# A change to a kernel

A Trainium2 kernel in raw Bass. Each change is traced through the code before it is run; then its result is given, and at the end why.

## The inputs

From the reference program:

~~~python
kernel_name = 'mk_hybrid_d4_jaxref_r8_7088c0'
~~~

The reference program's inputs, by name, type and shape:

~~~text
L0_attn_a_x: float32 [4, 512, 128]
L0_attn_a_c_attn_w: float32 [384, 128]
L0_attn_a_c_attn_b: float32 [384]
L0_attn_a_q2l_w: float32 [32, 8]
L0_attn_a_q2l_b: float32 [32]
L0_attn_a_kv2l_w: float32 [32, 8]
L0_attn_a_kv2l_b: float32 [32]
L0_attn_a_l2o_w: float32 [8, 32]
L0_attn_a_l2o_b: float32 [8]
L0_attn_a_wqk_w: float32 [32, 32]
L0_attn_a_wqk_b: float32 [32]
L0_attn_a_cproj_w: float32 [128, 128]
L0_attn_a_cproj_b: float32 [128]
L0_attn_b_w_qkv: float32 [384, 128]
L0_attn_b_w_fc: float32 [128, 128]
L0_attn_b_b_fc: float32 [128]
L0_attn_b_gamma: float32 [128]
L0_attn_b_beta: float32 [128]
L0_ffn_Wg: float32 [128, 8]
L0_ffn_W1: float32 [8, 128, 176]
L0_ffn_W2: float32 [8, 128, 176]
L0_ffn_W3: float32 [8, 176, 128]
L0_ffn_Ws1: float32 [128, 352]
L0_ffn_Ws2: float32 [128, 352]
L0_ffn_Ws3: float32 [352, 128]
L1_attn_a_norm_w: float32 [128]
L1_attn_a_a: float32 [16, 64, 64]
L1_attn_a_b: float32 [16, 8, 64]
L1_attn_a_c: float32 [16, 64, 8]
L1_attn_a_skip: float32 [16, 8]
L1_attn_a_w_out: float32 [128, 128]
L1_attn_a_b_out: float32 [128]
L1_attn_b_Wqkv: float32 [384, 128]
L1_attn_b_bqkv: float32 [384]
L1_attn_b_Wproj: float32 [128, 128]
L1_attn_b_bproj: float32 [128]
L1_attn_b_scale: float32 []
L1_ffn_router_weight: float32 [16, 128]
L1_ffn_e_bias: float32 [16]
L1_ffn_gate_w: float32 [16, 64, 128]
L1_ffn_up_w: float32 [16, 64, 128]
L1_ffn_down_w: float32 [16, 128, 64]
L1_ffn_sh_gate_w: float32 [128, 128]
L1_ffn_sh_up_w: float32 [128, 128]
L1_ffn_sh_down_w: float32 [128, 128]
L2_attn_a_in_proj_w: float32 [512, 128]
L2_attn_a_conv_w: float32 [256, 4]
L2_attn_a_conv_b: float32 [256]
L2_attn_a_x_proj_w: float32 [96, 256]
L2_attn_a_dt_proj_w: float32 [256, 64]
L2_attn_a_dt_proj_b: float32 [256]
L2_attn_a_A_log: float32 [256, 16]
L2_attn_a_D: float32 [256]
L2_attn_a_out_proj_w: float32 [128, 256]
L2_attn_b_in_proj_w: float32 [512, 128]
L2_attn_b_conv_w: float32 [256, 4]
L2_attn_b_conv_b: float32 [256]
L2_attn_b_x1_proj_w: float32 [40, 256]
L2_attn_b_dt1_proj_w: float32 [256, 8]
L2_attn_b_dt1_proj_b: float32 [256]
L2_attn_b_A1_log: float32 [256, 16]
L2_attn_b_D1: float32 [256]
L2_attn_b_x2_proj_w: float32 [40, 256]
L2_attn_b_dt2_proj_w: float32 [256, 8]
L2_attn_b_dt2_proj_b: float32 [256]
L2_attn_b_A2_log: float32 [256, 16]
L2_attn_b_D2: float32 [256]
L2_attn_b_out_proj_w: float32 [128, 256]
L2_ffn_w1_w: float32 [512, 128]
L2_ffn_w1_s: float32 [512]
L2_ffn_w2_w: float32 [512, 128]
L2_ffn_w2_s: float32 [512]
L2_ffn_h1_w: float32 [512, 512]
L2_ffn_h1_s: float32 [512]
L2_ffn_h2_w: float32 [512, 512]
L2_ffn_h2_s: float32 [512]
L2_ffn_w3_w: float32 [128, 512]
L2_ffn_w3_s: float32 [128]
L3_attn_a_Wq: float32 [256, 128]
L3_attn_a_Wk: float32 [256, 128]
L3_attn_a_Wv: float32 [256, 128]
L3_attn_a_Wo: float32 [128, 256]
L3_attn_b_Wk: float32 [128, 128]
L3_attn_b_Wv: float32 [128, 128]
L3_attn_b_Wr: float32 [128, 128]
L3_attn_b_Wo: float32 [128, 128]
L3_attn_b_time_decay: float32 [128]
L3_attn_b_time_first: float32 [128]
L3_ffn_phi_w: float32 [2048, 128]
L3_ffn_phi_b: float32 [2048]
L3_ffn_expert_w: float32 [64, 128, 128]
L3_ffn_expert_b: float32 [64, 128]
~~~

## The kernel

This version passes the check below. Parts that the changes do not touch are left out, as marked.

~~~python
from contextlib import ExitStack, contextmanager
import numpy as np
import concourse.bass as bass
from concourse import mybir
F32 = mybir.dt.float32
BF16 = mybir.dt.bfloat16
F16 = mybir.dt.float16
U32 = mybir.dt.uint32
ALU = mybir.AluOpType
ACT = mybir.ActivationFunctionType
AX = mybir.AxisListType
P = 128
BATCH, TIME = 4, 512
TOKENS = BATCH * TIME
CHUNK = 512
CHUNKS = TOKENS // CHUNK
# ... lines 17 to 45 left out
def fixed(tensor, j):
    return tensor[:, j * CHUNK:(j + 1) * CHUNK]
class InnerNorm:
    SEMAPHORES = "n_centred n_squared n_var n_logged n_rstd n_normed"
    def __init__(self, g, sems, centre, var, sq, rstd, arrived=None):
        self.g, self.centre, self.var, self.sq, self.rstd, self.arrived = g, centre, var, sq, rstd, arrived
        self.centred, self.squared, self.var_ready, self.logged, self.rstd_ready, self.normed = sems
# ... lines 53 to 56 left out
        nc.tensor.matmul(self.centre[c], g.centre, fixed(g.resid, c), start=True, stop=True).then_inc(self.centred, 1)
# ... lines 58 to 92 left out
def latent_attention(g):
    nc, bank, w = g.nc, g.bank, g.w["l0a"]
    HEADS, HD, LAT, GROUPS, STEP = 16, 8, 32, 4, 4
    ITEMS = STEP * QT
    TURNS = CHUNKS * GROUPS
    RING, VALUES, FIRST = 12, 3, 1
    SCALE = LAT ** -0.5
    PARTS_DMA = 12 * 16
    MAXIMA = slice(96, 96 + 2 * STEP)
    with stage(g, InnerNorm.SEMAPHORES + " table_cast qkv_ready qkv_kept lat_ready turned roped qk_ready x_kept q1_kept k1_kept rest_ready k2_kept q2_kept low_kept "
# ... lines 103 to 136 left out
        def low(m):
            return bank[0] if m == 1 else bank[6]
        def high(m):
# ... lines 140 to 147 left out
        with nc.Block() as block:
# ... lines 149 to 326 left out
            def _(act):
                def keep_qkv(c):
                    for i in range(3):
                        act.wait_ge(qkv_ready, c * 3 + i + 1)
                        nc.scalar.activation(qkv[:, i, :], bank[6 + i % 2], ACT.Identity,
                                             bias=w["bqkv"][:, i:i + 1]).then_inc(qkv_kept, 1)
# ... lines 333 to 379 left out
                for i in range(TURNS * ITEMS):
# ... lines 381 to 385 left out
                    nc.scalar.activation(pt[:, i % RING, kt * P:CHUNK], bank[i % 2][:, kt * P:CHUNK], ACT.Exp,
                                         scale=SCALE).then_inc(exp_ready, 1)
# ... lines 388 to 449 left out
            def _(dve):
                def rope(i, m):
                    bias = ("q2l_b", "kv2l_b")[i]
# ... lines 453 to 591 left out
class TopTwoRouter:
    pack, squash, experts = "l0f", ACT.Copy, 8
    shared, routed, width = (11, 12, 13), tuple(range(11)), 176
    LAG, AHEAD, LOGITS_AT, SQUASH_AT, EXP_AT, TURN_AT, KEEP_AT = 15, 2, 1, 1, 5, 9, 9
# ... lines 596 to 613 left out
class GroupedRouter:
    pack, squash, experts = "l1f", ACT.Sigmoid, 16
    shared, routed, width = (8,), tuple(range(8)), 64
    LAG, AHEAD, LOGITS_AT, SQUASH_AT, EXP_AT, TURN_AT, KEEP_AT = 24, 2, 1, 1, None, 17, 17
    BESIDE = {n: (k + 1,) for k, n in enumerate((3, 6, 8, 9, 10, 12, 13, 14, 15, 17, 18, 19, 20, 21, 22))}
    SCALE, TINY = 2.5, 1e-20
# ... lines 620 to 657 left out
def gated_experts(g, router):
    nc, bank, w = g.nc, g.bank, g.w[router.pack]
# ... lines 660 to 663 left out
    RING, SLOTS, PIECES = LAG + 3, 12, 2 * 16
# ... lines 665 to 671 left out
    with stage(g, InnerNorm.SEMAPHORES + " gate_ready up_ready gated product_done weighed down_done resid_done cleared logit_ready "
# ... lines 673 to 677 left out
        gate = sb("f_gate", [P, 2, CHUNK])
# ... lines 679 to 696 left out
                    nc.tensor.matmul(bank[i % 2 * 2], w["gate"][:, m * P:(m + 1) * P], fixed(g.normed, c),
                                     start=True, stop=True).then_inc(gate_ready, 1)
                    if i >= 2:
                        pe.wait_ge(product_done, i - 1)
                    nc.tensor.matmul(bank[i % 2 * 2 + 1], w["up"][:, m * P:(m + 1) * P], fixed(g.normed, c),
                                     start=True, stop=True).then_inc(up_ready, 1)
# ... lines 703 to 813 left out
def plain_attention(g):
    nc, bank, w = g.nc, g.bank, g.w["l0b"]
    SCALE = P ** -0.5
    Q, K, V, H = bank[0], bank[1], bank[2], bank[3]
    with stage(g, InnerNorm.SEMAPHORES + " q_ready k_ready v_ready q_kept k_kept vsum_ready score_ready max_ready negated exp_ready "
# ... lines 819 to 837 left out
        rstd = sb("p_rstd", [P, CHUNK])
        t = sb("p_t", [P, CHUNK])
        with nc.Block() as block:
            @block.tensor
            def _(pe):
# ... lines 843 to 880 left out
                def centre(b):
# ... lines 882 to 887 left out
                def mean(b):
# ... lines 889 to 1003 left out
def recurrent_heads(g):
    nc, bank, w = g.nc, g.bank, g.w["l1a"]
# ... lines 1006 to 1008 left out
    BLOCKS, SPAN, RING = TIME // BLOCK, 128, 64
    RAISED, X_RAISED = 2.0 ** 15, 2.0 ** 12
    PRODUCTS = ((0, 0), (0, 1), (1, 0), (1, 1), (2, 0))
    ITEMS = PAIRS * len(PRODUCTS)
    with stage(g, InnerNorm.SEMAPHORES + " weights_bounded a1_kept a_split b_raised b1_kept b_rest b2_kept b_rest2 b3_kept b_spread "
# ... lines 1014 to 1037 left out
        with nc.Block() as block:
# ... lines 1039 to 1114 left out
            def _(act):
# ... lines 1116 to 1129 left out
                for i in range(TIME):
                    blk, s = divmod(i, BLOCK)
                    for grp in range(2):
                        if i:
                            act.wait_ge(drive[grp], i)
                        nc.scalar.activation(now[:, grp, :], columns_of(blk, grp)[:, s, :], ACT.Tanh,
                                             scale=RAISED ** -2).then_inc(state[grp], 1)
# ... lines 1137 to 1175 left out
            def _(dve):
# ... lines 1177 to 1181 left out
                def scale(j):
# ... lines 1183 to 1227 left out
def cumulative_attention(g):
    nc, bank, w = g.nc, g.bank, g.w["l1b"]
# ... lines 1230 to 1232 left out
    with stage(g, InnerNorm.SEMAPHORES + " set_up shifts_ready falls_ready proj_ready shifted lowered exp_ready v_kept raised_k raised_q kv_done ksum "
# ... lines 1234 to 1253 left out
        with nc.Block() as block:
# ... lines 1255 to 1298 left out
            def _(act):
# ... lines 1300 to 1308 left out
                def keep_values(b):
# ... lines 1310 to 1312 left out
                    nc.scalar.activation(v[:, b % 2, :], bank[HOME[b % 2][2]], ACT.Identity,
                                         bias=w["bqkv"][:, 2:3]).then_inc(v_kept, 1)
# ... lines 1315 to 1344 left out
                nc.vector.tensor_scalar(fall[:, :], w["scale"], -1.0, None, ALU.mult).then_inc(falls_ready, 1)
# ... lines 1346 to 1382 left out
def scans_and_dense(g):
    nc, bank = g.nc, g.bank
    one, two, ffn = g.w["l2a"], g.w["l2b"], g.w["l2f"]
# ... lines 1386 to 1392 stand in the diff
    D_RING, D_AHEAD = 5, 3
    FIRST = 3
    ORDER = (3, 0, 1, 2)
    HIDDEN, ROW = 6, 51
# ... lines 1397 to 1421 left out
    def rate_slot(t):
        return 23 + late(t) if prepares(t) else 9
# ... lines 1424 to 1435 left out
    def pre_rounds(t):
        found = {}
        if prepares(t):
            j = conv_job(t)
            found |= {("centre", j): 2 + late(t), ("mean", j): 4 + late(t), ("conv", j, 0): 8 + late(t), ("conv", j, 1): 11 + late(t),
                      ("parts", t + 1): 16 + late(t), ("rate", t + 1): rate_slot(t)}
        elif t + 1 < TURNS:
            found |= {("parts", t + 1): 0, ("rate", t + 1): 9}
            if conv_job(t) is not None:
                found |= {("conv", conv_job(t), 0): 16, ("conv", conv_job(t), 1): 21}
        if gate_job(t) is not None:
            found |= {("gate", gate_job(t), 0): 19, ("gate", gate_job(t), 1): 24}
# ... lines 1448 to 1450 left out
    pre_at = {name: k for k, name in enumerate([name for t in range(TURNS) for name in pre_rounds(t)] + [("out", JOBS - 1)])}
    def place(d, o):
        return DENSE_AT[d] + o + 4 * sum(p <= o for p in PAUSES[d])
    dense_slot = {place(d, o): (d, o) for d in range(HIDDEN) for o in range(ROW)}
# ... lines 1455 to 1474 stand in the diff
        skip = sb("s_skip", [P, 2, 2])
        through = sb("s_through", [P, 2, 2, P])
        u = sb("s_u", [P, U_RING, 2, CHUNK])
        z = sb("s_z", [P, Z_RING, 2, CHUNK])
        small = sb("s_small", [96, CHUNK])
        y = sb("s_y", [P, 2, CHUNK])
        delta = sb("s_delta", [P, 2, 2, CHUNK])
# ... lines 1482 to 1489 left out
        d_scale = sb("s_dscale", [P, CHUNK])[:, :]
        low = sb("s_low", [P, HID, CHUNK])
        high = sb("s_high", [P, HID, CHUNK])
        norm = InnerNorm(g, sems[:6], bank[4:8], bank[2:4], dbu[:, 0:4, 0, :], dbu[:, 0:4, 1, :])
        DECAYS = (bank[1], bank[4], bank[5], fourth[:, :])
        CONV = ((PRE, bank[1]), (bank[6], bank[7]))
        GATES = (bank[4], bank[5])
        RATES = (bank[1], bank[4])
        def u_there(eng, j):
            if j < 2:
                eng.wait_ge(conv_kept, 2 * j + 2)
            else:
                eng.wait_ge(u_ready, j - 1)
        def z_there_all(eng, j):
            if j == 0:
# ... lines 1505 to 1510 stand in the diff
            else:
                eng.wait_ge(dt_kept, 1)
        def b_there(eng, s):
            eng.wait_ge(b_in[s % B_RING], 16 * (s // B_RING + 1))
        def c_there(eng, s):
            eng.wait_ge(c_in[s % C_RING], 16 * (s // C_RING + 1))
        def c_used(eng, s):
            if by_vector(s):
                eng.wait_ge(term_vector, vector_steps(s) + 1)
            else:
                eng.wait_ge(term_pool, pool_steps(s) + 1)
# ... lines 1522 to 1529 left out
        def tail_tile(n, m):
            return high[:, m, :] if n == 0 else dbu[:, 2 + m // 2, m % 2, :]
        with nc.Block() as block:
            @block.tensor
            def _(pe):
# ... lines 1535 to 1540 left out
                def first_turn():
                    def rate(half):
                        nc.tensor.matmul(RATES[half], one["dtw0"][:, half * P:(half + 1) * P], small[0:64, :],
                                         start=True, stop=True).then_inc(lead_rate, 1)
                    pe.wait_ge(conv_kept, 2)
                    for half in range(2):
                        mm = nc.tensor.matmul(PRE[0:96, :], one["xall0"][:, half * 96:(half + 1) * 96], u[:, 0, half, :],
                                              start=(half == 0), stop=(half == 1))
                    mm.then_inc(parts_ready, 1)
                    pe.wait_ge(dt_kept, 1)
                    rate(0)
                    pe.wait_ge(z_kept, 1)
                    rate(1)
                def open_pre(name):
                    if pre_at[name]:
                        pe.wait_ge(pre_free, pre_at[name])
# ... lines 1557 to 1564 stand in the diff
                    open_pre(("parts", t))
                    u_there(pe, j)
                    if r:
                        pe.wait_ge(turned_over, 1)
                    for half in range(2):
                        mm = nc.tensor.matmul(PRE[0:width, :], w[f"xall{r}"][:, half * width:(half + 1) * width], u[:, j % U_RING, half, :],
                                              start=(half == 0), stop=(half == 1))
                    mm.then_inc(pre_ready, 1)
                def rates(t):
                    w, r, rank, width = weights_of(t)
# ... lines 1575 to 1582 stand in the diff
                        if j >= CHUNKS:
                            pe.wait_ge(p_normed, j - CHUNKS + 1)
                            pe.wait_ge(taps_ready, 2)
                    for k in ((3, 2), (1, 0))[third]:
                        gap = TAPS - 1 - k
                        mm = nc.tensor.matmul(PRE[:, gap:], layer(j)["taps"][:, (2 * k + half) * P:(2 * k + half + 1) * P],
                                              fixed(g.normed, j % CHUNKS)[:, 0:CHUNK - gap], start=(gap == 0), stop=(k == 0))
                    if third:
                        mm.then_inc(pre_ready, 1)
                def gates(j, half):
                    open_pre(("gate", j, half))
                    if j >= CHUNKS:
                        pe.wait_ge(p_normed, j - CHUNKS + 1)
                    nc.tensor.matmul(PRE, layer(j)["in"][:, (2 + half) * P:(3 + half) * P], fixed(g.normed, j % CHUNKS),
# ... lines 1597 to 1603 stand in the diff
                    pe.wait_ge(p_squared, j - CHUNKS + 1)
# ... lines 1605 to 1611 stand in the diff
                    mm.then_inc(pre_ready, 1)
                def chain(t, s):
                    if prepares(t):
                        at, j = s - late(t), conv_job(t)
                        if at == 2:
                            centre(j)
                        if at == 4:
                            mean(j)
# ... lines 1620 to 1633 left out
                    if t + 1 < TURNS and s == rate_slot(t):
                        rates(t + 1)
                    if gate_job(t) is not None and s in (19, 24):
                        gates(gate_job(t), int(s == 24))
                    if ended_job(t) is not None and s == out_slot(t):
                        project_out(ended_job(t))
                def turn_back(j, half):
# ... lines 1641 to 1650 stand in the diff
                    source = low if name == "h1" else high
                    if part == 0:
                        open_spare((d, (name, m)))
                    for i in ((0, 1), (2, 3))[part]:
# ... lines 1655 to 1661 stand in the diff
                def dense(d, o):
                    x = fixed(g.normed, d % CHUNKS)
# ... lines 1664 to 1685 stand in the diff
                        hidden(d, "h2", (o - 35) // 3, (o - 35) % 3)
                    if o in (48, 49):
                        if o == 48:
                            open_spare((d, "out"))
                        for i in ((0, 1), (2, 3))[o - 48]:
# ... lines 1691 to 1697 stand in the diff
                    if at in back_slot:
                        turn_back(*back_slot[at])
                    if at in dense_slot:
                        dense(*dense_slot[at])
                def add_up(s, half):
# ... lines 1703 to 1713 left out
                        pe.wait_ge(term_pool, pool_steps(s) + 1)
                    for q in range(QT):
                        mm = nc.tensor.matmul(turned(q, half), term[:, s % 4, half, q * P:(q + 1) * P], g.ident, is_transpose=True,
# ... lines 1717 to 1723 stand in the diff
                    for k in range(HID):
                        if layer_of == 0:
                            pe.wait_ge(t_product, HID * i + k + 1)
                        else:
                            pe.wait_ge(t_acted, 2 * HID * i + k + 1)
                        source = low[:, k, :] if layer_of == 0 else tail_tile(0, k)
                        mm = nc.tensor.matmul(home, ffn[("h1", "h2")[layer_of]][:, k * CHUNK + m * P:k * CHUNK + (m + 1) * P], source,
                                              start=(k == 0), stop=(k == HID - 1))
                    mm.then_inc(t_act, 1)
                def tail_dense(i):
                    x = fixed(g.normed, 2 + i)
                    pe.wait_ge(t_normed, i + 1)
                    for m in range(HID):
                        if m >= 2:
                            pe.wait_ge(t_gated, HID * i + m - 1)
                        nc.tensor.matmul(bank[4 + m % 2], ffn["w1"][:, m * P:(m + 1) * P], x, start=True, stop=True).then_inc(t_gate, 1)
                        if m >= 2:
                            pe.wait_ge(t_product, HID * i + m - 1)
                        nc.tensor.matmul(bank[6 + m % 2], ffn["w2"][:, m * P:(m + 1) * P], x, start=True, stop=True).then_inc(t_up, 1)
# ... lines 1743 to 1756 left out
                        mm = nc.tensor.matmul(PRE, ffn["w3"][:, k * P:(k + 1) * P], tail_tile(1, k), start=(k == 0), stop=(k == HID - 1))
# ... lines 1758 to 1771 left out
                for s in range(STEPS + 3):
# ... lines 1773 to 1778 left out
                    if t < TURNS:
# ... lines 1780 to 1784 left out
                        add_up(s - 2, 0)
                        add_up(s - 2, 1)
                pe.wait_ge(scan_done, 2 * STEPS)
# ... lines 1788 to 1794 stand in the diff
                tail_dense(1)
            @block.scalar
            def _(act):
# ... lines 1798 to 1801 left out
                def decays(s, half):
                    t, n = divmod(s, N)
                    i = 2 * s + half
# ... lines 1805 to 1811 stand in the diff
                        act.wait_ge(scan_done, i - DECAY_RING + 1)
                    a = 0 if t < CHUNKS else 1 + t % 2
                    nc.scalar.activation(DECAYS[i % DECAY_RING], delta[:, t % 2, half, :], ACT.Exp,
                                         scale=decay[:, a, half * N + n:half * N + n + 1]).then_inc(da_ready, 1)
# ... lines 1816 to 1829 stand in the diff
                    if ju is not None:
                        act.wait_ge(pre_free, pre_at[("conv", ju, 1)] + 1)
                        nc.scalar.activation(u[:, ju % U_RING], u[:, ju % U_RING], ACT.Silu).then_inc(u_ready, 1)
                    if jz is not None:
                        act.wait_ge(pre_free, pre_at[("gate", jz, 1)] + 1)
                        nc.scalar.activation(z[:, jz % Z_RING], z[:, jz % Z_RING], ACT.Silu).then_inc(z_ready, 1)
                    nc.scalar.preload_act_table_set("natural_log_exp_and_others")
                def keep_parts(t):
                    w, r, rank, width = weights_of(t)
                    act.wait_ge(pre_ready, pre_at[("parts", t)] + 1)
                    act.wait_ge(rows_stored, 16 * t)
                    nc.scalar.copy(small[0:width, :], PRE[0:width, :]).then_inc(pre_free, 1)
                def soften(t):
                    w, r, rank, width = weights_of(t)
                    if t >= 2:
                        act.wait_ge(du_done, t - 1)
# ... lines 1846 to 1853 stand in the diff
                    if j > CHUNKS:
                        act.wait_ge(p_normed, j - CHUNKS)
                    nc.scalar.activation(p_scale, PRE, ACT.Square).then_inc(p_squared, 1)
                    nc.scalar.copy(fixed(g.normed, j - CHUNKS), PRE).then_inc(pre_free, 1)
                def invert(j):
                    act.wait_ge(pre_ready, pre_at[("mean", j)] + 1)
                    nc.scalar.activation(p_scale, PRE, ACT.Ln, bias=g.eps5).then_inc(pre_free, 1)
                    act.wait_ge(pre_free, pre_at[("mean", j)] + 1)
                    nc.scalar.activation(p_scale, p_scale, ACT.Exp, scale=-0.5).then_inc(p_rstd, 1)
                def keep_sums(j):
                    act.wait_ge(y_added, (last_turn_of(j) + 1) * 2 * N)
                    if j:
                        act.wait_ge(pre_ready, pre_at[("out", j - 1)] + 1)
                    for k in range(2):
                        nc.scalar.copy(y[:].rearrange("p h (q c) -> p q h c", c=P)[:, 2 * k:2 * k + 2], bank[6 + k].rearrange("p (q h c) -> p q h c", h=2, c=P)).then_inc(y_kept, 1)
                def chain(t, s):
# ... lines 1870 to 1886 left out
                    if t + 1 < TURNS and s == rate_slot(t) + 1:
# ... lines 1888 to 1894 left out
                        keep_sums(ended_job(t))
                    if t == 0 and s == 30:
                        act.wait_ge(g.loaded["l2b"], 16)
# ... lines 1898 to 1923 stand in the diff
                    if o == 13:
                        bend(d, "gate", high, ACT.Silu, ffn["s1"], gated, "silu_and_others")
                    if o in (24, 27, 30):
                        keep_scaled(d, "h1", (o - 24) // 3, high, ffn["sh1"])
                    if o == 33:
                        bend(d, "h1", high, ACT.Gelu, ffn["sh1"], act_done, "gelu_and_others")
                    if o in (37, 40, 43):
                        keep_scaled(d, "h2", (o - 37) // 3, low, ffn["sh2"])
                    if o == 46:
                        bend(d, "h2", low, ACT.Gelu, ffn["sh2"], act_done, "gelu_and_others")
                def slot(t, s):
                    chain(t, s)
                    if SLOTS * t + s in dense_slot:
                        dense(*dense_slot[SLOTS * t + s])
                def first_silu(j, half):
                    act.wait_ge(conv_ready, 2 * j + half + 1)
                    nc.scalar.activation(u[:, j, half, :], CONV[j][half], ACT.Silu, bias=one["conv_b"][:, half:half + 1]).then_inc(conv_kept, 1)
                def tail_scale(i, centred, home_var, scale):
                    act.wait_ge(t_centred, i + 1)
                    nc.scalar.activation(scale, centred, ACT.Square).then_inc(t_squared, 1)
                    act.wait_ge(t_var, i + 1)
                    nc.scalar.activation(scale, home_var, ACT.Ln, bias=g.eps5).then_inc(t_logged, 1)
                    act.wait_ge(t_logged, i + 1)
                    nc.scalar.activation(scale, scale, ACT.Exp, scale=-0.5).then_inc(t_rstd, 1)
                def tail_gates(i):
                    nc.scalar.preload_act_table_set("silu_and_others")
                    for m in range(HID):
                        act.wait_ge(t_gate, HID * i + m + 1)
                        if m >= 2:
                            act.wait_ge(t_product, HID * i + m - 1)
                        nc.scalar.activation(dbu[:, 0, m % 2, :], bank[4 + m % 2], ACT.Silu, scale=ffn["s1"][:, m:m + 1]).then_inc(t_gated, 1)
                def tail_acts(i):
                    nc.scalar.preload_act_table_set("gelu_and_others")
# ... lines 1957 to 1963 stand in the diff
                first_silu(0, 1)
                for half in range(2):
                    act.wait_ge(z_there, half + 1)
                    nc.scalar.activation(z[:, 0, half, :], GATES[half], ACT.Silu).then_inc(z_kept, 1)
                nc.scalar.preload_act_table_set("softplus")
                act.wait_ge(parts_ready, 1)
                nc.scalar.copy(small[0:96, :], PRE[0:96, :]).then_inc(dt_kept, 1)
                act.wait_ge(lead_rate, 1)
                nc.scalar.activation(delta[:, 0, 0, :], RATES[0], ACT.Softplus, bias=one["dtb0"][:, 0:1]).then_inc(lead_delta, 1)
                act.wait_ge(lead_rate, 2)
                nc.scalar.activation(delta[:, 0, 1, :], RATES[1], ACT.Softplus, bias=one["dtb0"][:, 1:2]).then_inc(delta_done, 1)
                act.wait_ge(norm.normed, CHUNKS)
                nc.scalar.preload_act_table_set("natural_log_exp_and_others")
                act.wait_ge(delta_done, 1)
# ... lines 1978 to 1984 left out
                for s in range(STEPS):
                    t, n = divmod(s, N)
                    if s + 1 < STEPS and s + 1 > 2:
                        decays(s + 1, 0)
                    slot(t, 2 * n)
                    if s + 1 < STEPS and s + 1 > 2:
# ... lines 1991 to 1997 stand in the diff
                tail_acts(0)
                tail_gates(1)
                tail_acts(1)
            @block.gpsimd
# ... lines 2002 to 2008 stand in the diff
                    nc.gpsimd.tensor_tensor(du[:, t % 2], delta[:, t % 2], u[:, j % U_RING], ALU.mult).then_inc(du_done, 1)
                def times_b(s):
                    t, n = divmod(s, N)
                    if n == 0 or s == 1:
                        pool.wait_ge(du_done, t + 1)
# ... lines 2014 to 2048 left out
            def _(dve):
# ... lines 2050 to 2059 left out
                for half in range(2):
                    nc.vector.tensor_scalar(through[:, 0, half, :], g.ident, one["d0"][:, half:half + 1], None, ALU.mult).then_inc(through_ready, 1)
                u_there(dve, 0)
                dve.wait_ge(lead_delta, 1)
                nc.vector.tensor_tensor(du[:, 0, 0, :], delta[:, 0, 0, :], u[:, 0, 0, :], ALU.mult)
                dve.wait_ge(delta_done, 1)
                nc.vector.tensor_tensor(du[:, 0, 1, :], delta[:, 0, 1, :], u[:, 0, 1, :], ALU.mult).then_inc(du_done, 1)
                dve.wait_ge(du_done, 1)
                b_there(dve, 0)
# ... lines 2069 to 2094 stand in the diff
                        gate(*back_slot[at - 1])
                    if ended_job(t) is not None and s == out_slot(t) + 2:
                        add(ended_job(t))
                    if at in dense_slot:
# ... lines 2099 to 2135 left out
                def tail_scale(i, centred, scale):
                    dve.wait_ge(t_rstd, i + 1)
                    nc.vector.tensor_tensor(fixed(g.normed, 2 + i), centred, scale, ALU.mult).then_inc(t_normed, 1)
# ... lines 2139 to 2142 left out
                        nc.vector.scalar_tensor_tensor(out=low[:, m, :], in0=bank[6 + m % 2], scalar=ffn["s2"][:, m:m + 1], in1=dbu[:, 0, m % 2, :],
                                                       op0=ALU.mult, op1=ALU.mult).then_inc(t_product, 1)
# ... lines 2145 to 2147 left out
                    nc.vector.scalar_tensor_tensor(out=x, in0=PRE, scalar=ffn["s3"], in1=x, op0=ALU.mult, op1=ALU.add).then_inc(t_resid, 1)
# ... lines 2149 to 2190 left out
def unit_attention(g):
    nc, bank, w = g.nc, g.bank, g.w["l3a"]
# ... lines 2193 to 2195 left out
    with stage(g, InnerNorm.SEMAPHORES + " proj_ready v_ready lowered exp_ready raised squared ss_ready rooted logged inv_ready unit_ready "
# ... lines 2197 to 2208 left out
        def place(s):
            b, k = divmod(s, PAIRS)
            return b, k // QT, k % QT
# ... lines 2212 to 2447 left out
def decayed_sum(g):
    nc, bank, w = g.nc, g.bank, g.w["l3b"]
    HOME = ((6, 7, 0), (1, 2, 3))
    with stage(g, InnerNorm.SEMAPHORES + " rate_ready decay_ready bonus_ready filled spread first_set proj_ready k_kept gate_ready kv_ready "
# ... lines 2452 to 2460 left out
        gate = sb("w_gate", [P, 2, CHUNK])
# ... lines 2462 to 2549 left out
def soft_experts(g):
    nc, bank, w = g.nc, g.bank, g.w["l3f"]
    SLOTS, EXPERTS, SLOT = 2048, 64, 32
# ... lines 2553 to 2557 left out
    with ExitStack() as ctx:
        yt = ctx.enter_context(nc.sbuf_tensor(f"x_yt_{g.count}", [P, STILES, P], F32))
        with stage(g, InnerNorm.SEMAPHORES + " turned xt_kept logit_ready max_ready lowered raw_kept exp_ready "
# ... lines 2561 to 2569 left out
            UNIT = 2
            UNITS = TILES // UNIT
            WIDTH = UNIT * P
            spare = sb("x_spare", [P, UNIT, SLOTS])
            xt = spare[:, 0, :].rearrange("p (t c) -> p t c", c=P)
            bias = g.bias_parts
# ... lines 2576 to 2594 left out
            def home(u):
# ... lines 2596 to 3014 left out
        for r, (rank, (xp, dtw, dtb, alog, d)) in enumerate(zip(ranks, names)):
# ... lines 3016 to 3036 left out
def build(nc, args, places, first=0, last=99):
    g = Core(nc)
    with ExitStack() as ctx:
        def sb(name, shape, dtype=F32):
            return ctx.enter_context(nc.sbuf_tensor(name, shape, dtype))
        g.resid = sb("resid", [P, TOKENS])
        g.normed = sb("normed", [P, TOKENS])
# ... lines 3044 to 3046 left out
        g.bank = [psum[:, i, :] for i in range(8)]
# ... lines 3048 to 3060 left out
        g.ident_bf, g.before, g.ones3 = (cbf[n] for n in ("ident", "before", "ones3"))
# ... lines 3062 to 3112 left out
        for part, blocks in ((slice(0, 1), ("l0a",)), (slice(1, 4), ("l0f", "l0b")),
# ... lines 3114 to 3117 left out
            with ExitStack() as turn:
# ... lines 3119 to 3126 left out
                if "l3f" in blocks:
                    g.bias_parts = turn.enter_context(nc.sbuf_tensor("bias_parts", [96, 2048], BF16))
# ... lines 3129 to 3178 left out
~~~

## The check

Each version is built for the chip and then run in the instruction-level simulator with its race detector on. The run must end, and the outputs must be finite and agree with the reference within bounds. A version can fail by a data race, a semaphore race, a deadlock, NaN or inf, wrong values, a read of memory that it has not written, or a refusal by the build. The simulator fills memory that was never written with NaN and refuses most reads of bytes that still belong to an earlier tile.

## Change 1, to the kernel above

~~~diff
--- before.py
+++ after.py
@@ -1386,7 +1386,7 @@
     N, TAPS, HID = 16, 4, 4
     JOBS, TURNS = 2 * CHUNKS, 3 * CHUNKS
     STEPS, SLOTS = TURNS * N, 2 * N
-    PRE, SPARE, RATE = bank[0], bank[2], bank[3]
+    PRE, SPARES = bank[0], (bank[2], bank[3])
     U_RING, Z_RING = 3, 2
     B_RING, C_RING, C_LATER = 6, 6, 4
     DECAY_RING = 4
@@ -1455,20 +1455,22 @@
     back_slot = {at + 2 * half: (j, half) for j, at in enumerate(BACK_AT) for half in range(2)}
     starts = ({"centre": 0, "mean": 2, "out": 48} | {("gate", m): 6 + 2 * m for m in range(HID)} | {("up", m): 14 + 2 * i for i, m in enumerate(ORDER)}
               | {("h1", m): 22 + 3 * m for m in range(HID)} | {("h2", m): 35 + 3 * m for m in range(HID)})
-    spare_rounds = {(d, name): place(d, o) for d in range(HIDDEN) for name, o in starts.items()}
+    spare_rounds = {("rate", t): SLOTS * (t - 1) + rate_slot(t - 1) for t in range(1, TURNS)}
+    spare_rounds |= {(d, name): place(d, o) for d in range(HIDDEN) for name, o in starts.items()}
     spare_rounds |= {("back", j, half): at for at, (j, half) in back_slot.items()}
     spare_at = {name: k for k, name in enumerate(sorted(spare_rounds, key=spare_rounds.get) + [("back", JOBS - 1, 0), ("back", JOBS - 1, 1)])}
     with stage(g, InnerNorm.SEMAPHORES + " decay_ready negated through_ready taps_ready turned_over conv_ready conv_kept z_there z_kept "
-                  "parts_ready u_ready z_ready dt_kept lead_rate rate_ready lead_delta delta_done du_done "
+                  "parts_ready u_ready z_ready dt_kept lead_rate lead_delta delta_done du_done "
                   "rows_stored da_ready dbu_ready scan_done first_made term_vector term_pool y_added y_kept "
-                  "pre_ready pre_free spare_ready spare_free p_squared p_rstd p_normed d_squared d_rstd d_normed gated act_done "
+                  "pre_ready pre_free spare_ready spare_free0 spare_free1 p_squared p_rstd p_normed d_squared d_rstd d_normed gated act_done "
                   "t_centred t_squared t_var t_logged t_rstd t_normed t_gate t_gated t_up t_product t_act t_acted t_out t_resid "
                   + " ".join([f"b_in{k}" for k in range(B_RING)] + [f"c_in{k}" for k in range(C_RING)])) as (sb, sems):
         (decay_ready, negated, through_ready, taps_ready, turned_over, conv_ready, conv_kept, z_there, z_kept,
-         parts_ready, u_ready, z_ready, dt_kept, lead_rate, rate_ready, lead_delta, delta_done, du_done,
+         parts_ready, u_ready, z_ready, dt_kept, lead_rate, lead_delta, delta_done, du_done,
          rows_stored, da_ready, dbu_ready, scan_done, first_made, term_vector, term_pool, y_added, y_kept,
-         pre_ready, pre_free, spare_ready, spare_free, p_squared, p_rstd, p_normed, d_squared, d_rstd, d_normed, gated, act_done,
+         pre_ready, pre_free, spare_ready, spare_free0, spare_free1, p_squared, p_rstd, p_normed, d_squared, d_rstd, d_normed, gated, act_done,
          t_centred, t_squared, t_var, t_logged, t_rstd, t_normed, t_gate, t_gated, t_up, t_product, t_act, t_acted, t_out, t_resid) = sems[6:59]
+        spare_free = (spare_free0, spare_free1)
         b_in, c_in = sems[59:59 + B_RING], sems[59 + B_RING:]
         wide = nc.dram_tensor(f"s_wide_{g.count}", (TURNS, 32, CHUNK), F32).ap()
         decay = sb("s_decay", [P, 3, 2 * N])
@@ -1505,6 +1507,19 @@
                 eng.wait_ge(z_kept, 2)
             else:
                 eng.wait_ge(z_ready, j)
+        def spare(name):
+            return SPARES[spare_at[name] % 2]
+        def spare_made(eng, name):
+            eng.wait_ge(spare_ready, spare_at[name] + 1)
+        def spare_read(eng, name):
+            eng.wait_ge(spare_free[spare_at[name] % 2], spare_at[name] // 2 + 1)
+        def read(name):
+            return spare_free[spare_at[name] % 2]
+        def delta_there(eng, t):
+            if t:
+                spare_read(eng, ("rate", t))
+            else:
+                eng.wait_ge(delta_done, 1)
         def parts_there(eng, t):
             if t:
                 eng.wait_ge(pre_free, pre_at[("parts", t)] + 1)
@@ -1557,8 +1572,8 @@
                     else:
                         pe.wait_ge(dt_kept, 1)
                 def open_spare(name):
-                    if spare_at[name]:
-                        pe.wait_ge(spare_free, spare_at[name])
+                    if spare_at[name] >= 2:
+                        pe.wait_ge(spare_free[spare_at[name] % 2], spare_at[name] // 2)
                 def parts(t):
                     w, r, rank, width = weights_of(t)
                     j = job_of(t)
@@ -1575,8 +1590,8 @@
                     open_pre(("rate", t))
                     parts_there(pe, t)
                     nc.tensor.matmul(PRE, w[f"dtw{r}"][:, 0:P], small[0:rank, :], start=True, stop=True).then_inc(pre_ready, 1)
-                    pe.wait_ge(delta_done, t)
-                    nc.tensor.matmul(RATE, w[f"dtw{r}"][:, P:2 * P], small[0:rank, :], start=True, stop=True).then_inc(rate_ready, 1)
+                    open_spare(("rate", t))
+                    nc.tensor.matmul(spare(("rate", t)), w[f"dtw{r}"][:, P:2 * P], small[0:rank, :], start=True, stop=True).then_inc(spare_ready, 1)
                 def conv(j, half, third):
                     if third == 0:
                         open_pre(("conv", j, half))
@@ -1597,7 +1612,7 @@
                                      start=True, stop=True).then_inc(pre_ready, 1)
                 def centre(j):
                     open_pre(("centre", j))
-                    pe.wait_ge(spare_free, spare_at[(j - CHUNKS, "out")] + 1)
+                    spare_read(pe, (j - CHUNKS, "out"))
                     nc.tensor.matmul(PRE, g.centre, fixed(g.resid, j - CHUNKS), start=True, stop=True).then_inc(pre_ready, 1)
                 def mean(j):
                     open_pre(("mean", j))
@@ -1605,7 +1620,8 @@
                     nc.tensor.matmul(PRE, g.mean_of, p_scale, start=True, stop=True).then_inc(pre_ready, 1)
                 def project_out(j):
                     open_pre(("out", j))
-                    pe.wait_ge(spare_free, spare_at[("back", j, 1)] + 1)
+                    spare_read(pe, ("back", j, 0))
+                    spare_read(pe, ("back", j, 1))
                     for half in range(2):
                         mm = nc.tensor.matmul(PRE, layer(j)["out"][:, half * P:(half + 1) * P], y[:, half, :],
                                               start=(half == 0), stop=(half == 1))
@@ -1641,10 +1657,11 @@
                     open_spare(("back", j, half))
                     pe.wait_ge(through_ready, 2 if j < CHUNKS else 4)
                     pe.wait_ge(y_kept, 2 * j + 2)
-                    nc.tensor.matmul(SPARE, through[:, j // CHUNKS, half, :], u[:, j % U_RING, half, :],
+                    home = spare(("back", j, half))
+                    nc.tensor.matmul(home, through[:, j // CHUNKS, half, :], u[:, j % U_RING, half, :],
                                      start=True, stop=True, skip_group_check=True)
                     for q in range(QT):
-                        mm = nc.tensor.matmul(SPARE[:, q * P:(q + 1) * P], y[:, half, q * P:(q + 1) * P], g.ident, is_transpose=True,
+                        mm = nc.tensor.matmul(home[:, q * P:(q + 1) * P], y[:, half, q * P:(q + 1) * P], g.ident, is_transpose=True,
                                               start=False, stop=True, skip_group_check=True)
                     mm.then_inc(spare_ready, 1)
                 def hidden(d, name, m, part):
@@ -1655,7 +1672,7 @@
                         k = ORDER[i]
                         if name == "h2" and i and m == 0:
                             pe.wait_ge(act_done, 6 * d + i)
-                        mm = nc.tensor.matmul(SPARE, ffn[name][:, k * CHUNK + m * P:k * CHUNK + (m + 1) * P], source[:, k, :],
+                        mm = nc.tensor.matmul(spare((d, (name, m))), ffn[name][:, k * CHUNK + m * P:k * CHUNK + (m + 1) * P], source[:, k, :],
                                               start=(i == 0), stop=(i == HID - 1))
                     if part:
                         mm.then_inc(spare_ready, 1)
@@ -1664,22 +1681,22 @@
                     if o == 0:
                         open_spare((d, "centre"))
                         pe.wait_ge(pre_free, pre_at[("out", d)] + 1)
-                        nc.tensor.matmul(SPARE, g.centre, fixed(g.resid, d % CHUNKS), start=True, stop=True).then_inc(spare_ready, 1)
+                        nc.tensor.matmul(spare((d, "centre")), g.centre, fixed(g.resid, d % CHUNKS), start=True, stop=True).then_inc(spare_ready, 1)
                     if o == 2:
                         open_spare((d, "mean"))
                         pe.wait_ge(d_squared, d + 1)
-                        nc.tensor.matmul(SPARE, g.mean_of, d_scale, start=True, stop=True).then_inc(spare_ready, 1)
+                        nc.tensor.matmul(spare((d, "mean")), g.mean_of, d_scale, start=True, stop=True).then_inc(spare_ready, 1)
                     if 6 <= o < 14 and o % 2 == 0:
                         m = (o - 6) // 2
                         open_spare((d, ("gate", m)))
                         if m == 0:
                             pe.wait_ge(g.loaded["l2f"], 16)
                             pe.wait_ge(d_normed, d + 1)
-                        nc.tensor.matmul(SPARE, ffn["w1"][:, m * P:(m + 1) * P], x, start=True, stop=True).then_inc(spare_ready, 1)
+                        nc.tensor.matmul(spare((d, ("gate", m))), ffn["w1"][:, m * P:(m + 1) * P], x, start=True, stop=True).then_inc(spare_ready, 1)
                     if 14 <= o < 22 and o % 2 == 0:
                         m = ORDER[(o - 14) // 2]
                         open_spare((d, ("up", m)))
-                        nc.tensor.matmul(SPARE, ffn["w2"][:, m * P:(m + 1) * P], x, start=True, stop=True).then_inc(spare_ready, 1)
+                        nc.tensor.matmul(spare((d, ("up", m))), ffn["w2"][:, m * P:(m + 1) * P], x, start=True, stop=True).then_inc(spare_ready, 1)
                     if 22 <= o < 34 and (o - 22) % 3 < 2:
                         hidden(d, "h1", (o - 22) // 3, (o - 22) % 3)
                     if 35 <= o < 47 and (o - 35) % 3 < 2:
@@ -1691,7 +1708,7 @@
                             k = ORDER[i]
                             if i:
                                 pe.wait_ge(act_done, 6 * d + 3 + i)
-                            mm = nc.tensor.matmul(SPARE, ffn["w3"][:, k * P:(k + 1) * P], low[:, k, :], start=(i == 0), stop=(i == HID - 1))
+                            mm = nc.tensor.matmul(spare((d, "out")), ffn["w3"][:, k * P:(k + 1) * P], low[:, k, :], start=(i == 0), stop=(i == HID - 1))
                         if o == 49:
                             mm.then_inc(spare_ready, 1)
                 def beside(at):
@@ -1717,7 +1734,7 @@
                                               start=(fresh and half == 0 and q % 2 == 0), stop=True, skip_group_check=True)
                     mm.then_inc(y_added, 1)
                 def tail_hidden(i, n):
-                    home = (bank[1], bank[3], SPARE)[n % 3]
+                    home = (bank[1], bank[3], bank[2])[n % 3]
                     layer_of, m = divmod(n, HID)
                     if n >= 3:
                         pe.wait_ge(t_acted, 2 * HID * i + n - 2)
@@ -1788,7 +1805,7 @@
                 nc.tensor.matmul(bank[1], g.centre, fixed(g.resid, 2), start=True, stop=True).then_inc(t_centred, 1)
                 turn_back(JOBS - 1, 0)
                 pe.wait_ge(t_squared, 1)
-                nc.tensor.matmul(bank[3], g.mean_of, d_scale, start=True, stop=True).then_inc(t_var, 1)
+                nc.tensor.matmul(bank[5], g.mean_of, d_scale, start=True, stop=True).then_inc(t_var, 1)
                 turn_back(JOBS - 1, 1)
                 project_out(JOBS - 1)
                 tail_dense(0)
@@ -1805,7 +1822,7 @@
                     if i < DECAY_RING:
                         act.wait_ge(z_kept, 2)
                     if n == 0 and half == 0 and t:
-                        act.wait_ge(delta_done, t + 1)
+                        delta_there(act, t)
                     if n == 0 and t == CHUNKS:
                         act.wait_ge(negated, 2)
                     if i >= DECAY_RING:
@@ -1816,14 +1833,15 @@
                 def keep_conv(j, half):
                     act.wait_ge(pre_ready, pre_at[("conv", j, half)] + 1)
                     if j >= U_RING:
-                        act.wait_ge(spare_ready, spare_at[("back", j - U_RING, 1)] + 1)
+                        spare_made(act, ("back", j - U_RING, 1))
                         act.wait_ge(du_done, last_turn_of(j - U_RING) + 1)
                     nc.scalar.activation(u[:, j % U_RING, half, :], PRE, ACT.Identity,
                                          bias=layer(j)["conv_b"][:, half:half + 1]).then_inc(pre_free, 1)
                 def keep_gate(j, half):
                     act.wait_ge(pre_ready, pre_at[("gate", j, half)] + 1)
                     if j >= Z_RING:
-                        act.wait_ge(spare_free, spare_at[("back", j - Z_RING, 1)] + 1)
+                        spare_read(act, ("back", j - Z_RING, 0))
+                        spare_read(act, ("back", j - Z_RING, 1))
                     nc.scalar.copy(z[:, j % Z_RING, half, :], PRE).then_inc(pre_free, 1)
                 def squash(ju, jz):
                     nc.scalar.preload_act_table_set("silu_and_others")
@@ -1846,8 +1864,8 @@
                     nc.scalar.preload_act_table_set("softplus")
                     act.wait_ge(pre_ready, pre_at[("rate", t)] + 1)
                     nc.scalar.activation(delta[:, t % 2, 0, :], PRE, ACT.Softplus, bias=w[f"dtb{r}"][:, 0:1]).then_inc(pre_free, 1)
-                    act.wait_ge(rate_ready, t)
-                    nc.scalar.activation(delta[:, t % 2, 1, :], RATE, ACT.Softplus, bias=w[f"dtb{r}"][:, 1:2]).then_inc(delta_done, 1)
+                    spare_made(act, ("rate", t))
+                    nc.scalar.activation(delta[:, t % 2, 1, :], spare(("rate", t)), ACT.Softplus, bias=w[f"dtb{r}"][:, 1:2]).then_inc(read(("rate", t)), 1)
                     nc.scalar.preload_act_table_set("natural_log_exp_and_others")
                 def square(j):
                     act.wait_ge(pre_ready, pre_at[("centre", j)] + 1)
@@ -1898,26 +1916,26 @@
                         for r in range(2):
                             nc.scalar.activation(decay[:, 1 + r, :], two[f"alog{r}"], ACT.Exp).then_inc(decay_ready, 1)
                 def keep_scaled(d, name, m, home, scale):
-                    act.wait_ge(spare_ready, spare_at[(d, (name, m))] + 1)
-                    nc.scalar.activation(home[:, m, :], SPARE, ACT.Identity, scale=scale[:, m:m + 1]).then_inc(spare_free, 1)
+                    spare_made(act, (d, (name, m)))
+                    nc.scalar.activation(home[:, m, :], spare((d, (name, m))), ACT.Identity, scale=scale[:, m:m + 1]).then_inc(read((d, (name, m))), 1)
                 def bend(d, name, home, function, scale, done, table):
                     nc.scalar.preload_act_table_set(table)
-                    act.wait_ge(spare_ready, spare_at[(d, (name, HID - 1))] + 1)
-                    nc.scalar.activation(home[:, HID - 1, :], SPARE, function, scale=scale[:, HID - 1:HID]).then_inc(spare_free, 1)
+                    spare_made(act, (d, (name, HID - 1)))
+                    nc.scalar.activation(home[:, HID - 1, :], spare((d, (name, HID - 1))), function, scale=scale[:, HID - 1:HID]).then_inc(read((d, (name, HID - 1))), 1)
                     for m in range(HID - 1):
                         nc.scalar.activation(home[:, m, :], home[:, m, :], function).then_inc(done, 1)
                     nc.scalar.preload_act_table_set("natural_log_exp_and_others")
                 def dense(d, o):
                     if o == 1:
-                        act.wait_ge(spare_ready, spare_at[(d, "centre")] + 1)
+                        spare_made(act, (d, "centre"))
                         if d:
                             act.wait_ge(d_normed, d)
-                        nc.scalar.activation(d_scale, SPARE, ACT.Square).then_inc(d_squared, 1)
-                        nc.scalar.copy(fixed(g.normed, d % CHUNKS), SPARE).then_inc(spare_free, 1)
+                        nc.scalar.activation(d_scale, spare((d, "centre")), ACT.Square).then_inc(d_squared, 1)
+                        nc.scalar.copy(fixed(g.normed, d % CHUNKS), spare((d, "centre"))).then_inc(read((d, "centre")), 1)
                     if o == 3:
-                        act.wait_ge(spare_ready, spare_at[(d, "mean")] + 1)
-                        nc.scalar.activation(d_scale, SPARE, ACT.Ln, bias=g.eps5).then_inc(spare_free, 1)
-                        act.wait_ge(spare_free, spare_at[(d, "mean")] + 1)
+                        spare_made(act, (d, "mean"))
+                        nc.scalar.activation(d_scale, spare((d, "mean")), ACT.Ln, bias=g.eps5).then_inc(read((d, "mean")), 1)
+                        spare_read(act, (d, "mean"))
                         nc.scalar.activation(d_scale, d_scale, ACT.Exp, scale=-0.5).then_inc(d_rstd, 1)
                     if o in (7, 9, 11):
                         keep_scaled(d, "gate", (o - 7) // 2, high, ffn["s1"])
@@ -1957,7 +1975,7 @@
                     for n in range(2 * HID):
                         act.wait_ge(t_act, 2 * HID * i + n + 1)
                         scale = ffn["sh1" if n < HID else "sh2"][:, n % HID:n % HID + 1]
-                        nc.scalar.activation(tail_tile(n // HID, n % HID), (bank[1], bank[3], SPARE)[n % 3], ACT.Gelu,
+                        nc.scalar.activation(tail_tile(n // HID, n % HID), (bank[1], bank[3], bank[2])[n % 3], ACT.Gelu,
                                              scale=scale).then_inc(t_acted, 1)
                 nc.scalar.preload_act_table_set("silu_and_others")
                 first_silu(0, 0)
@@ -1991,7 +2009,7 @@
                         decays(s + 1, 1)
                     slot(t, 2 * n + 1)
                 keep_sums(JOBS - 1)
-                tail_scale(0, bank[1], bank[3], d_scale)
+                tail_scale(0, bank[1], bank[5], d_scale)
                 tail_gates(0)
                 nc.scalar.preload_act_table_set("natural_log_exp_and_others")
                 tail_scale(1, bank[4], bank[5], p_scale)
@@ -2002,7 +2020,7 @@
             def _(pool):
                 def inputs(t):
                     j = job_of(t)
-                    pool.wait_ge(delta_done, t + 1)
+                    delta_there(pool, t)
                     u_there(pool, j)
                     if t >= 2:
                         pool.wait_ge(dbu_ready, (t - 1) * N - 1)
@@ -2069,26 +2087,26 @@
                 for half in range(2):
                     nc.vector.tensor_tensor(dbu[:, 0, half, :], du[:, 0, half, :], bb[:, 0, :], ALU.mult).then_inc(first_made, 1)
                 def gate(j, half):
-                    dve.wait_ge(spare_ready, spare_at[("back", j, half)] + 1)
+                    spare_made(dve, ("back", j, half))
                     z_there_all(dve, j)
                     if j:
                         dve.wait_ge(pre_ready, pre_at[("out", j - 1)] + 1)
-                    nc.vector.tensor_tensor(y[:, half, :], z[:, j % Z_RING, half, :], SPARE, ALU.mult).then_inc(spare_free, 1)
+                    nc.vector.tensor_tensor(y[:, half, :], z[:, j % Z_RING, half, :], spare(("back", j, half)), ALU.mult).then_inc(read(("back", j, half)), 1)
                 def add(j):
                     dve.wait_ge(pre_ready, pre_at[("out", j)] + 1)
                     x = fixed(g.resid, j % CHUNKS)
                     nc.vector.tensor_tensor(x, x, PRE, ALU.add).then_inc(pre_free, 1)
                 def product(d, i):
                     m = ORDER[i]
-                    dve.wait_ge(spare_ready, spare_at[(d, ("up", m))] + 1)
+                    spare_made(dve, (d, ("up", m)))
                     if i:
                         dve.wait_ge(gated, 3 * d + i)
-                    nc.vector.scalar_tensor_tensor(out=low[:, m, :], in0=SPARE, scalar=ffn["s2"][:, m:m + 1], in1=high[:, m, :],
-                                                   op0=ALU.mult, op1=ALU.mult).then_inc(spare_free, 1)
+                    nc.vector.scalar_tensor_tensor(out=low[:, m, :], in0=spare((d, ("up", m))), scalar=ffn["s2"][:, m:m + 1], in1=high[:, m, :],
+                                                   op0=ALU.mult, op1=ALU.mult).then_inc(read((d, ("up", m))), 1)
                 def add_dense(d):
-                    dve.wait_ge(spare_ready, spare_at[(d, "out")] + 1)
+                    spare_made(dve, (d, "out"))
                     x = fixed(g.resid, d % CHUNKS)
-                    nc.vector.scalar_tensor_tensor(out=x, in0=SPARE, scalar=ffn["s3"], in1=x, op0=ALU.mult, op1=ALU.add).then_inc(spare_free, 1)
+                    nc.vector.scalar_tensor_tensor(out=x, in0=spare((d, "out")), scalar=ffn["s3"], in1=x, op0=ALU.mult, op1=ALU.add).then_inc(read((d, "out")), 1)
                 def slot(t, s):
                     at = SLOTS * t + s
                     if at - 1 in back_slot:
~~~

### Trace

**Step 1. The hunks, in order.**
- `SPARE`, `RATE` become `SPARES = (bank[2], bank[3])`.
- `spare_rounds` gains `("rate", t)` for t = 1..11. `rate_ready` goes; `spare_free` splits into `spare_free0`/`spare_free1`.
- New helpers are `spare`, `spare_made`, `spare_read`, `read` and `delta_there`.
- `open_spare` waits only on the semaphore of its own bank.
- `rates`, `centre`, `project_out`, `turn_back`, `hidden`, `dense` (TensorE) use the helpers.
- The tail: third home spelled `bank[2]`, and `t_var` moves from `bank[3]` to `bank[5]`.
- ScalarE: `decays`, `keep_conv`, `keep_gate`, `soften`, `keep_scaled`, `bend`, `dense`.
- GpSimd: `inputs` uses `delta_there`. VectorE: `gate`, `product`, `add_dense` use the helpers.

**Step 2. Does the semaphore list still fill `sems[6:59]`?** One name leaves (`rate_ready`) and one becomes two. The net is zero, both lists change alike, and `b_in` still begins at 59.

**Step 3. Are the two counters coherent?** Round k uses bank k % 2. Its writer waits for `spare_free[k % 2] >= k // 2`, and its reader adds one.
- k = 0 and k = 1 skip the wait.
- k = 2 needs 1 on semaphore 0, which is round 0 read.
- k = 7 needs 3 on semaphore 1, which is rounds 1, 3 and 5 read.

Reader increments on one bank come from ScalarE and VectorE. Each is separated from the next by a TensorE write that waits for the first, and then by `spare_made`. No two increments of one semaphore are unordered.

**Step 4. Is `delta` still published?** `soften(t)` writes half 0, then half 1, then raises `read(("rate", t))`. `delta_there` waits for that round's count. Turn 0 keeps `delta_done`, raised once in the prologue, so `wait_ge(delta_done, 1)` is met. Both halves come from one in-order engine whose last write carries the increment, so this place holds.

**Step 5. What did the old `open_spare` order besides the bank?** The old line was `pe.wait_ge(spare_free, spare_at[name])`: every earlier round had been read. A reader's instruction also writes its result into SBUF, so the wait covered the result of round k−1. The new line covers rounds up to k−2 of the same bank, and round k−1 sits in the other bank. Question: does any matmul use the result of round k−1 with no wait of its own?

**Step 6. `h2`, m = 0.** `starts` puts (`h1`, 3) at 22 + 9 = 31 and (`h2`, 0) at 35. If nothing falls between, they are rounds k−1 and k.
- Reader of (`h1`, 3): `bend(d, "h1", high, ACT.Gelu, ...)` at o == 33. Its first activation writes `high[:, 3, :]` and raises `read((d, ("h1", 3)))`.
- TensorE at o = 35: `hidden(d, "h2", 0, 0)`, source `high`, i over (0, 1). With i = 0, `k = ORDER[0] = 3`, so it reads `high[:, 3, :]`.
- Waits: `open_spare` needs round k−2, which is (`h1`, 2), read by `keep_scaled` at o = 30. The other line is `if name == "h2" and i and m == 0: pe.wait_ge(act_done, 6 * d + i)`, skipped when i = 0.

So the first `h2` matmul reads column 3 of `high` with no wait on the Gelu that writes it. Before the change, `spare_free >= k` included that write.

With i = 1, `act_done >= 6d + 1` is raised by a later ScalarE instruction, after the Gelu. It comes too late for the i = 0 matmul already issued in front of it.

**Step 7. Does some other TensorE wait supply the edge?** Between ScalarE's slot o = 33 and TensorE's slot o = 35 lies one scan step.
- `add_up` waits on terms of an older step. Those need decays issued by ScalarE at about step s − 3, since `decays(s + 1, ...)` is issued a step ahead. That ScalarE point lies before the bend.
- The `chain` waits on `pre_free` occur only in certain slots.
- A rate or back round between the two would make (`h1`, 3) round k−2 and restore the edge. `PAUSES` and `DENSE_AT` are left out, so which d are spared is not shown.

There are 11 rates and 8 back pairs, the last of them after the dense work. They would have to fall exactly in this gap for all six d, and also in the gaps of the next step.

**Step 8. The same pattern elsewhere.**
- `out`, o = 48: i = 0 reads `low[:, 3, :]`, written by `bend(d, "h2", low, ...)` at o = 46. The guard is `if i:`, so i = 0 has none. `open_spare((d, "out"))` reaches only (`h2`, 2) when (`h2`, 3) is the round before.
- `h1`, m = 0: part 1, i = 3 reads `low[:, ORDER[3]] = low[:, 2, :]`, written by `product(d, 3)` from round (`up`, 2), the last up and round k−1. `hidden` has no wait for `h1` but `open_spare`, which now reaches only the third up. Products 0 to 2 are covered and product 3 is not.

Where no extra round falls between, that makes three uncovered reads per d and eighteen in all. The Trainium skill's overview says engines are independent and need a semaphore between them.

**Step 9. `mean` and `gate`.** `mean` waits `d_squared` and `gate` 0 waits `d_normed`. Both have explicit edges and do not rest on the neighbouring round.

**Step 10. Split rounds.** `hidden` and `out` start in one slot and raise `spare_ready` in the next. A rate issued in between would raise first and be counted as the split round. Whether `rate_slot` meets such a slot depends on omitted constants, so nothing is claimed.

**Step 11. The tail.** `bank[5]` takes `t_var` after `scan_done >= 2 * STEPS`, when the decays there have been consumed. `tail_dense(0)` waits `t_normed`, which follows the Ln reading `bank[5]`. Because `bank[3]` may now hold the last back round, the move avoids an overlap. `project_out` waits for both back reads before the tail's use of banks 2 and 3. These places are ordered.

**Step 12. `keep_gate` and `project_out`.** Each waits for both back halves separately, which replaces the cumulative count in either parity. This is sound.

**Step 13. Weighing.** Bank reuse is well guarded, but the cumulative wait also guarded SBUF results, and that is lost at `h2` 0, `out` and `h1` 0. No wait closes the ScalarE write of `high[:, 3, :]` against the TensorE read. A detector that follows semaphores should report an unordered write and read in the first dense rows where no extra round intervenes. Wrong values may follow, but the missing order is met first. The forecast is a data race.

Verdict before the run: it fails with a data race (chance of passing: 5 in 100).

### Result

The version failed with a data race.

~~~text
RaceCondition: Single-core race (core 0)
READ(s_high_9) without proper synchronization with prior op WRITE(s_high_9) which is Activation instruction #1936, but this READ is only synchronized with Activation instructions through #1935.
Prior Instruction I-35531 : ACT Activation wait:S[spare_ready_9]>=9 out=[dt.float32@s_high_9_set+1024:[[2048, 128], [1, 512]]] in=[dt.float32@psum_set+1024:[[4096, 128], [1, 512]], 0, dt.float32@w_l2f_set+5634:[[5649, 128], [1, 1]], 0] func=ActivationFunctionType.Identity  update:S[spare_free0_9]++1
Current Instruction I-35547 : ACT Activation out=[dt.float32@s_high_9_set+1024:[[2048, 128], [1, 512]]] in=[dt.float32@s_high_9_set+1024:[[2048, 128], [1, 512]], 0, 1, 0] func=ActivationFunctionType.Silu  update:S[gated_9]++1
~~~

## Trying a fix

The message's write is `keep_scaled` for ("gate", 2): column offset 1024, bank 2, `spare_ready` >= 9, hence round 8. The read is `bend`'s in-place Silu of that column. `bend` waits only for gate 3's matmul. Formerly `open_spare` made that matmul wait for gate 2's read. The change's per-bank wait reaches only round k-2, gate 1, so ScalarE is not synchronized with its own write, #1936. A repair must supply the round k-1 edges without shutting both banks at every opening. `bend` therefore waits for column HID - 2. The same slip leaves product 0 without gate 3, `h1` 0 without product 3, `h2` 0 without `h1` 3, and `out` without `h2` 3; each gets a `spare_read` beside its consumer.

~~~diff
--- before.py
+++ after.py
@@ -1673,4 +1673,8 @@
                         if name == "h2" and i and m == 0:
                             pe.wait_ge(act_done, 6 * d + i)
+                        if name == "h2" and i == 0 and m == 0:
+                            spare_read(pe, (d, ("h1", k)))
+                        if name == "h1" and i == HID - 1 and m == 0:
+                            spare_read(pe, (d, ("up", k)))
                         mm = nc.tensor.matmul(spare((d, (name, m))), ffn[name][:, k * CHUNK + m * P:k * CHUNK + (m + 1) * P], source[:, k, :],
                                               start=(i == 0), stop=(i == HID - 1))
@@ -1709,4 +1713,6 @@
                             if i:
                                 pe.wait_ge(act_done, 6 * d + 3 + i)
+                            else:
+                                spare_read(pe, (d, ("h2", k)))
                             mm = nc.tensor.matmul(spare((d, "out")), ffn["w3"][:, k * P:(k + 1) * P], low[:, k, :], start=(i == 0), stop=(i == HID - 1))
                         if o == 49:
@@ -1923,4 +1929,5 @@
                     spare_made(act, (d, (name, HID - 1)))
                     nc.scalar.activation(home[:, HID - 1, :], spare((d, (name, HID - 1))), function, scale=scale[:, HID - 1:HID]).then_inc(read((d, (name, HID - 1))), 1)
+                    spare_read(act, (d, (name, HID - 2)))
                     for m in range(HID - 1):
                         nc.scalar.activation(home[:, m, :], home[:, m, :], function).then_inc(done, 1)
@@ -2102,4 +2109,6 @@
                     if i:
                         dve.wait_ge(gated, 3 * d + i)
+                    else:
+                        spare_read(dve, (d, ("gate", m)))
                     nc.vector.scalar_tensor_tensor(out=low[:, m, :], in0=spare((d, ("up", m))), scalar=ffn["s2"][:, m:m + 1], in1=high[:, m, :],
                                                    op0=ALU.mult, op1=ALU.mult).then_inc(read((d, ("up", m))), 1)
~~~

Each added wait names the round whose SBUF result is used next, and the old cumulative wait already implied it, so no new cycle arises. Later increments of that bank follow the counted one through the TensorE write. The main risk is a second fault: a rate round falling between the two parts of a split `hidden` or `out` round would raise `spare_ready` out of order, and `PAUSES` and `DENSE_AT` are not printed. Passing is somewhat more likely than not. Chance of passing: 66 in 100.

The patched version passed the check.

The run confirms that the reported race is gone and that no fault of the check remains; the patched version was not run on a chip. The patch cures the fault and keeps the two banks. It gives up the overlap of a consumer with the reader whose result it needs. The waits were not tested one by one, and whether each wait beyond the reported one was needed rests on left-out lines, which decide where the rate and back rounds fall. Calling round k-2 "gate 1" guesses at left-out lines; the message fixes only round 8.

## Why change 1 failed

The deciding rule, as the message shows it: even between two ScalarE instructions, a read after a write needs a completion wait or an explicit drain. Before the change that wait was transitive, through the cumulative count in `open_spare` and the matmul it held back.

Chip, not run: for the named pair it is unclear. The Trainium skill (VectorE page) reports stale same-engine reads, including a ScalarE accumulator, but a DVE case clears with one intervening op, and at least three activations stand between these two. The cross-engine reads have no such cushion and could return stale data.

The trace in hindsight. The forecast of a data race was right. The reported pair is not one the trace named: step 5 found the lost cumulative wait, which decided it, but asked only "does any matmul use the result of round k−1". The in-place loop in `bend` and `product` with i = 0 were never examined. Step 8's "three uncovered reads per d" is therefore an undercount: where no other round falls between, product 0 and the in-place read of column HID - 2 in each of the three `bend` calls make up to four more. Step 13's list of places leaves them out too.

The deciding numbers of steps 3, 6 and 8 hold: `h1` 3 starts at 31, `h2` 0 at 35, k = 7 needs 3, and ORDER[3] = 2.

The patched version adds waits for all three reads of steps 6 and 8. The first run stopped earlier, so no run shows those reads failing.

Steps 7 and 10 rest on left-out lines, and step 8's "eighteen in all" depends on the left-out `DENSE_AT` and `PAUSES`.

To carry over. When one cumulative "bank read" counter is split per bank, list every consumer of a reader's SBUF result, on all engines and including in-place work on the reader's own engine, and check which relied on a round of another bank, such as the round just before.
